# Output projection of the gated linear attention moved from fp32 matmuls to three-term float32r hi/lo products, with buffers rearranged to hold the splits

A Trainium2 kernel in raw Bass, reviewed for correctness before it was run.

## The reference

~~~python
import numpy as np
import jax
import jax.numpy as jnp
def _softmax(x, axis=-1):
    return jax.nn.softmax(x, axis=axis)
def _gelu(x):
    return jax.nn.gelu(x, approximate=True)
def _silu(x):
    return jax.nn.silu(x)
def _sigmoid(x):
    return jax.nn.sigmoid(x)
def _layernorm(x, axis=-1, eps=1e-05):
    m = jnp.mean(x, axis=axis, keepdims=True)
    v = jnp.var(x, axis=axis, keepdims=True)
    return (x - m) / jnp.sqrt(v + eps)
def _scatter_add(tgt, idx, src, axis=0):
    return tgt.at[idx].add(src)
def _segment_sum(src, seg, n):
    return jax.ops.segment_sum(src, seg, n)
kernel_name = 'mk_perceiver_d1_seqx_r4_82156e'
def setup_inputs(seed: int=0):
    np.random.seed(seed)
    _w = jnp.asarray
    def _rec_inputs():
        import jax
        import jax.numpy as jnp
        _rk = jax.random.key(seed)
        x = 0.0002417 + 0.9998 * jax.random.normal(jax.random.fold_in(_rk, 1), (64, 32, 256), jnp.float32)
        _lenS = 32 - jax.random.randint(jax.random.fold_in(_rk, 7), (64,), 0, max(1, 32 // 4) + 1, jnp.int32)
        _lenS2 = 257 - jax.random.randint(jax.random.fold_in(_rk, 8), (64,), 0, max(1, 257 // 4) + 1, jnp.int32)
        _ctx_1024P = jax.random.normal(jax.random.fold_in(_rk, 11), (64, 16, 256), jnp.float32)
        _ctx_1024c = jax.random.dirichlet(jax.random.fold_in(_rk, 511), 0.3 * jnp.ones((16,), jnp.float32), (64, 257))
        _ctx_1024t = jnp.einsum('bsk,bkd->bsd', _ctx_1024c, _ctx_1024P)
        _ctx_1024t = _ctx_1024t * jax.lax.rsqrt(jnp.mean(jnp.square(_ctx_1024t)) + 1e-12) * 0.953939
        ctx_1024 = 7.22013e-05 + 1.00017 * (_ctx_1024t + 0.3 * jax.random.normal(jax.random.fold_in(_rk, 611), (64, 257, 256), jnp.float32))
        return (x, ctx_1024)
    x, ctx_1024 = _rec_inputs()
    def _L0_xattn_setup():
        import jax, jax.numpy as jnp
        import numpy as np
        D_MODEL = 256
        B, S = (4, 512)
        key = jax.random.key(seed)
        ks = jax.random.split(key, 10)
        s = 1.0 / np.sqrt(D_MODEL)
        return {'k': jax.random.normal(ks[0], (B, S, D_MODEL), jnp.float32), 'v': jax.random.normal(ks[1], (B, S, D_MODEL), jnp.float32), 'q': jax.random.normal(ks[2], (B, S, D_MODEL), jnp.float32), 'Wk': jax.random.normal(ks[3], (D_MODEL, D_MODEL), jnp.float32) * s, 'Wv': jax.random.normal(ks[4], (D_MODEL, D_MODEL), jnp.float32) * s, 'bv': jnp.zeros((D_MODEL,), jnp.float32), 'Wq': jax.random.normal(ks[5], (D_MODEL, D_MODEL), jnp.float32) * s, 'bq': jnp.zeros((D_MODEL,), jnp.float32), 'Wo': jax.random.normal(ks[6], (D_MODEL, D_MODEL), jnp.float32) * s, 'bo': jnp.zeros((D_MODEL,), jnp.float32)}
    _L0_xattn_all = _L0_xattn_setup()
    _L0_xattn_in = {k: v for k, v in _L0_xattn_all.items() if k in ('Wk', 'Wv', 'bv', 'Wq', 'bq', 'Wo', 'bo')}
    del _L0_xattn_all
    def _L0_attn_setup():
        import jax, jax.numpy as jnp
        import numpy as np
        B, T, DIM = (2, 256, 256)
        H, D = (16, 64)
        key = jax.random.key(seed)
        k1, k2, k3, k4 = jax.random.split(key, 4)
        s = DIM ** (-0.5)
        return {'x': jax.random.normal(k1, (B, T, DIM), jnp.float32), 'w_qkv': jax.random.normal(k2, (DIM, 3 * H * D), jnp.float32) * s, 'w_gate': jax.random.normal(k3, (DIM, H * D), jnp.float32) * s, 'w_out': jax.random.normal(k4, (H * D, DIM), jnp.float32) * s}
    _L0_attn_all = _L0_attn_setup()
    _L0_attn_in = {k: v for k, v in _L0_attn_all.items() if k in ('w_qkv', 'w_gate', 'w_out')}
    del _L0_attn_all
    def _L0_ffn_setup():
        import jax, jax.numpy as jnp
        import numpy as np
        NUM_EXPERTS = 8
        TOP_K = 2
        DIM = 256
        HIDDEN = 1024
        B, S = (2, 256)
        key = jax.random.key(seed)
        k_x, k_g, k_1, k_2, k_3 = jax.random.split(key, 5)
        s_d = 1.0 / np.sqrt(DIM)
        s_h = 1.0 / np.sqrt(HIDDEN)
        return {'x': jax.random.normal(k_x, (B, S, DIM), dtype=jnp.float32), 'gate_w': jax.random.normal(k_g, (NUM_EXPERTS, DIM), dtype=jnp.float32) * s_d, 'w1': jax.random.normal(k_1, (NUM_EXPERTS, HIDDEN, DIM), dtype=jnp.float32) * s_d, 'w2': jax.random.normal(k_2, (NUM_EXPERTS, DIM, HIDDEN), dtype=jnp.float32) * s_h, 'w3': jax.random.normal(k_3, (NUM_EXPERTS, HIDDEN, DIM), dtype=jnp.float32) * s_d}
    _L0_ffn_all = _L0_ffn_setup()
    _L0_ffn_in = {k: v for k, v in _L0_ffn_all.items() if k in ('gate_w', 'w1', 'w2', 'w3')}
    del _L0_ffn_all
    return {'x': x, 'ctx_1024': ctx_1024, 'L0_xattn_Wk': _L0_xattn_in['Wk'], 'L0_xattn_Wv': _L0_xattn_in['Wv'], 'L0_xattn_bv': _L0_xattn_in['bv'], 'L0_xattn_Wq': _L0_xattn_in['Wq'], 'L0_xattn_bq': _L0_xattn_in['bq'], 'L0_xattn_Wo': _L0_xattn_in['Wo'], 'L0_xattn_bo': _L0_xattn_in['bo'], 'L0_attn_w_qkv': _L0_attn_in['w_qkv'], 'L0_attn_w_gate': _L0_attn_in['w_gate'], 'L0_attn_w_out': _L0_attn_in['w_out'], 'L0_ffn_gate_w': _L0_ffn_in['gate_w'], 'L0_ffn_w1': _L0_ffn_in['w1'], 'L0_ffn_w2': _L0_ffn_in['w2'], 'L0_ffn_w3': _L0_ffn_in['w3']}
def reference(x, ctx_1024, L0_xattn_Wk, L0_xattn_Wv, L0_xattn_bv, L0_xattn_Wq, L0_xattn_bq, L0_xattn_Wo, L0_xattn_bo, L0_attn_w_qkv, L0_attn_w_gate, L0_attn_w_out, L0_ffn_gate_w, L0_ffn_w1, L0_ffn_w2, L0_ffn_w3):
    import jax
    import jax.numpy as jnp
    def _L0_xattn_ref(k, v, q, Wk, Wv, bv, Wq, bq, Wo, bo):
        import jax, jax.numpy as jnp
        import numpy as np
        D_MODEL = 256
        B, S = (4, 512)
        kp = jnp.einsum('bsd,ed->bse', k, Wk)
        vp = jnp.einsum('bsd,ed->bse', v, Wv) + bv
        qp = jnp.einsum('bsd,ed->bse', q, Wq) + bq
        scale = 1.0 / jnp.sqrt(jnp.float32(kp.shape[-1]))
        scores = jnp.einsum('bqd,bkd->bqk', qp, kp) * scale
        probs = jax.nn.softmax(scores, axis=-1)
        ctx = jnp.einsum('bqk,bkd->bqd', probs, vp)
        return jnp.einsum('bqd,ed->bqe', ctx, Wo) + bo
    def _L0_attn_ref(x, w_qkv, w_gate, w_out):
        import jax, jax.numpy as jnp
        import numpy as np
        B, T, DIM = (2, 256, 256)
        H, D = (16, 64)
        b, t, c = x.shape
        qkv = (x @ w_qkv).reshape(b, t, 3, H, D)
        q, k, v = (qkv[:, :, 0], qkv[:, :, 1], qkv[:, :, 2])
        gate = jax.nn.sigmoid((x @ w_gate).reshape(b, t, H, D))
        q = jax.nn.elu(q) + 1.0
        k = jax.nn.elu(k) + 1.0
        k_cum = jnp.cumsum(k, axis=1)
        kv = jnp.cumsum(k[..., None, :] * v[..., :, None], axis=1)
        numerator = jnp.einsum('bthj,bthij->bthi', q, kv)
        denominator = jnp.einsum('bthj,bthj->bth', q, k_cum)
        out = numerator / (denominator[..., None] + 1e-06)
        out = out * gate
        return out.reshape(b, t, H * D) @ w_out
    def _L0_ffn_ref(x, gate_w, w1, w2, w3):
        import jax, jax.numpy as jnp
        import numpy as np
        NUM_EXPERTS = 8
        TOP_K = 2
        DIM = 256
        HIDDEN = 1024
        B, S = (2, 256)
        orig_shape = x.shape
        xt = x.reshape(-1, orig_shape[-1])
        scores = xt @ gate_w.T
        top_vals, top_idx = jax.lax.top_k(scores, TOP_K)
        top_w = jax.nn.softmax(top_vals, axis=-1)
        combine = jnp.einsum('tke,tk->te', jax.nn.one_hot(top_idx, NUM_EXPERTS, dtype=xt.dtype), top_w)
        h = jax.nn.silu(jnp.einsum('td,ehd->eth', xt, w1)) * jnp.einsum('td,ehd->eth', xt, w3)
        ye = jnp.einsum('eth,edh->etd', h, w2)
        y = jnp.einsum('te,etd->td', combine, ye)
        return y.reshape(orig_shape)
    x = x + _L0_xattn_ref(ctx_1024, ctx_1024, _layernorm(x, axis=-1), L0_xattn_Wk, L0_xattn_Wv, L0_xattn_bv, L0_xattn_Wq, L0_xattn_bq, L0_xattn_Wo, L0_xattn_bo)
    x = x + _L0_attn_ref(_layernorm(x, axis=-1), L0_attn_w_qkv, L0_attn_w_gate, L0_attn_w_out)
    x = x + _L0_ffn_ref(_layernorm(x, axis=-1), L0_ffn_gate_w, L0_ffn_w1, L0_ffn_w2, L0_ffn_w3)
    return x
_drawn_inputs = setup_inputs
def setup_inputs(seed=0):
    import zlib
    import numpy as np
    out = dict(_drawn_inputs(seed))
    spreads = {'L0_xattn_bv': (0.0, 0.1), 'L0_xattn_bq': (0.0, 0.1), 'L0_xattn_bo': (0.0, 0.1)}
    factors = {}
    for name, (base, spread) in spreads.items():
        noise = np.random.default_rng([zlib.crc32(name.encode()), seed]).standard_normal(out[name].shape)
        drawn = base * np.exp(spread * noise) if base else spread * noise
        out[name] = jnp.asarray(drawn.astype(out[name].dtype))
    for name, factor in factors.items():
        out[name] = (out[name] * factor).astype(out[name].dtype)
    return out
~~~

## The kernel before

This version passed the check below.

Parts that the change does not touch are left out, as marked.

~~~python
from contextlib import ExitStack
import numpy as np
import concourse.bass as bass
from concourse import mybir
F32 = mybir.dt.float32
F32R = mybir.dt.float32r
I32 = mybir.dt.int32
U32 = mybir.dt.uint32
ALU = mybir.AluOpType
ACT = mybir.ActivationFunctionType
AX = mybir.AxisListType
P = 128
B, T, D = 64, 32, 256
S = 257
DC = D // P
BT = P // T
NT = B // BT
KC = S // P
H, HD = 16, 64
HF = H * HD
FC = HF // P
E, HID = 8, 1024
HC = HID // P
TOP = 2
SLOT_TILES = (TOP * NT * P + E * (P - 1)) // P
SLOTS = SLOT_TILES * P
MAXT = NT
LN_EPS = 1e-5
DEN_EPS = 1e-6
C_ID = 0
C_MASK = C_ID + P
C_TWOS = C_MASK + T
C_LOW = C_TWOS + P
C_ONES = C_LOW + P
C_BATCH = C_ONES + P
C_IOTA = C_BATCH + BT
C_STEP = C_IOTA + E
C_TILE = C_STEP + MAXT
# ... lines 39 to 42 left out
C_END = C_EPS2 + 1
def constants():
# ... lines 45 to 59 left out
    return c
def wait(eng, sem, value):
    if isinstance(value, int) and value <= 0:
        return
    eng.wait_ge(sem, value)
def skewed(eng, step, first, lo, hi, last):
    for t in range(first, lo):
# ... lines 67 to 70 left out
    for t in range(hi, last):
        step(t, t % 2)
def valid(t, n):
    return not isinstance(t, int) or 0 <= t < n
def program(nc, a, out):
    with ExitStack() as ctx:
        build(nc, ctx, a, out)
def build(nc, ctx, a, out):
    BASE = 16512
    TOP_ADDR = 229344
    EXP_BYTES = 2 * DC * HID * 4
    W13_AT = TOP_ADDR - E * EXP_BYTES
    EARLY = 2
    LATE_AT = W13_AT + EARLY * EXP_BYTES
    slab = ctx.enter_context(nc.sbuf_tensor("slab", [P, (TOP_ADDR - BASE) // 4], F32))
    at = {"low": BASE, "late": LATE_AT}
    def place(name, shape, dtype=F32, where="low"):
        n = 4
        for d in shape[1:]:
            n *= d
        t = nc.alloc_sbuf_tensor_at(name, shape, dtype, offset=at[where])
        at[where] += (n + 31) // 32 * 32
        return t
    con = place("con", [P, C_END])
    bn6 = [place(f"bn6_{i}", [P, NT, 6]) for i in range(3)]
    mean = [place(f"mean{i}", [P, NT]) for i in range(3)]
    rstd = [place(f"rstd{i}", [P, NT]) for i in range(3)]
    half = place("half", [P, NT])
    sq = place("sq", [P, NT])
    eps = place("eps", [P, 1])
    tile_e = place("tile_e", [P, SLOT_TILES], I32)
    slot_row = place("slot_row", [P, SLOT_TILES], I32)
    slot_w = place("slot_w", [P, SLOT_TILES])
    experts_at = at["low"]
    x_all = place("x_all", [P, NT, D])
    gw = place("gw", [P, DC, E])
    w_out = place("w_out", [P, FC, D])
    shared = at["low"]
    w13 = nc.alloc_sbuf_tensor_at("w13", [P, E, 2, DC, HID], F32, offset=W13_AT)
    ident = con[:, C_ID:C_ID + P]
    ones = con[:, C_ONES:C_ONES + P]
    wa_hi = nc.alloc_sbuf_tensor_at("wa_hi", [P, DC, 4 * HF], F32R, offset=TOP_ADDR - 2 * DC * 4 * HF * 4)
    wa_lo = nc.alloc_sbuf_tensor_at("wa_lo", [P, DC, 4 * HF], F32R, offset=TOP_ADDR - DC * 4 * HF * 4)
    SW = 512
    NPIECE = DC * 4 * HF // SW
    assert NPIECE == NT
    wq = place("wq", [P, DC, D], where="late")
    wk = place("wk", [P, DC, D], where="late")
    wv = place("wv", [P, DC, D], where="late")
    wo = place("wo", [P, DC, D], where="late")
    stage = place("stage", [P, 2, SW], where="late")
    ctx_n = place("ctx_n", [P, 2, BT, KC, D], where="late")
    ctx_t = place("ctx_t", [P, 2, BT, DC, S])
    ctx_l = place("ctx_l", [BT, 2, D])
    bqc = place("bqc", [P, DC])
    bvc = place("bvc", [P, DC])
    bor = place("bor", [1, D])
    bvb = place("bvb", [P, DC, P])
    m_qk = place("m_qk", [P, DC, D])
    c_qk = place("c_qk", [P, DC])
    w_vo = place("w_vo", [P, DC, D])
    bias = place("bias", [P, D])
    xn = place("xn", [P, 2, D])
    xnT = place("xnT", [P, 2, DC, P])
    qkT = place("qkT", [P, 2, DC, P])
    mx = place("mx", [P, 2, 1])
    nmx = place("nmx", [P, 2, 1])
    rs = place("rs", [P, 2, 1])
    rrs = place("rrs", [P, 2, 1])
    prob = place("prob", [P, 2, S + 3])
    p_last = place("p_last", [P, 2, BT])
    pT = place("pT", [P, 2, KC, P])
    pTl = place("pTl", [BT, 2, P])
    cn = place("cn", [P, D])
    cT = place("cT", [P, DC, P])
    zero = place("zero", [P, D])
    assert at["low"] <= W13_AT and at["late"] <= TOP_ADDR - 2 * DC * 4 * HF * 4, (at, W13_AT)
    at["low"], at["late"] = shared, LATE_AT
    att = place("att", [P, 2, FC, 2, T], where="late")
    den = place("den", [P, 2, FC * 2 * T], where="late")
    neg = place("neg", [P, 2, 512], where="late")
    ex = place("ex", [P, 2, 512], where="late")
    xn2 = place("xn2", [P, 2, D], where="late")
    assert at["late"] <= TOP_ADDR - 2 * DC * 4 * HF * 4
    qT = place("qT", [P, FC, 2 * P])
    kT = place("kT", [P, FC, 2 * P])
    xT_hi = place("xT_hi", [P, DC, 2 * P], F32R)
    xT_lo = place("xT_lo", [P, DC, 2 * P], F32R)
    v_sb = place("v_sb", [P, 2, HF])
    goT = place("goT", [P, 2, FC, 2 * P])
    assert at["low"] <= W13_AT, (at, W13_AT)
    PC = 1024
    at["low"] = experts_at + 10 * PC * 4
    at["late"] = LATE_AT
    xn3 = place("xn3", [P, NT, D], where="late")
    assert at["late"] <= LATE_AT + EXP_BYTES
    xT3 = place("xT3", [P, 2, DC, P])
    IN_SLOTS = 4
    sc = place("sc", [P, NT, E])
    m8 = place("m8", [P, NT, 8])
    i8 = place("i8", [P, NT, 8], U32)
    i8f = place("i8f", [P, NT, 8])
    first = place("first", [P, NT, E])
    second = place("second", [P, NT, E])
    both = place("both", [P, NT, E])
    scan = [place(f"scan{i}", [P, NT + 8, E]) for i in range(2)]
    cmp = place("cmp", [P, E, MAXT])
    tiles = [place(f"tiles{i}", [P, 4 + E]) for i in range(2)]
    slot = place("slot", [P, NT, E])
    prod = place("prod", [P, NT, E])
    posf = place("posf", [P, TOP * NT])
    pos = place("pos", [P, TOP * NT], I32)
    pos_tile = place("pos_tile", [P, TOP * NT], I32)
    pos_in = place("pos_in", [P, TOP * NT], I32)
    tilef = place("tilef", [P, TOP * NT])
    inf = place("inf", [P, TOP * NT])
    top_w = place("top_w", [P, TOP, NT])
    cmp2 = place("cmp2", [P, SLOT_TILES, E])
    tef = place("tef", [P, SLOT_TILES])
    dv = place("dv", [P, NT])
    e1 = place("e1", [P, NT])
    in_tile = place("in_tile", [P, TOP * NT, SLOT_TILES])
    what = place("what", [P, TOP * NT, 2, SLOT_TILES])
    in_slot = place("in_slot", [P, IN_SLOTS, 4, P])
    spare = place("spare", [P, SLOT_TILES])
    assert at["low"] <= W13_AT, (at, W13_AT)
    at["low"] = experts_at
    w_hi = place("w_hi", [P, 6, PC], F32R)
    w_lo = place("w_lo", [P, 6, PC], F32R)
    xs_sb = place("xs_sb", [P, D])
    xh = place("xh", [P, DC, P], F32R)
    xl = place("xl", [P, DC, P], F32R)
    h_sb = place("h_sb", [P, HID])
    hh = place("hh", [P, HC, P], F32R)
    hl = place("hl", [P, HC, P], F32R)
    w2_sb = place("w2_sb", [P, HC, D])
    y_sb = place("y_sb", [P, D])
    assert at["low"] <= W13_AT, (at, W13_AT)
    ps = ctx.enter_context(nc.psum_tensor("ps", [P, 8, 512], F32))
    xn_d = nc.dram_tensor("xn_d", ((NT + 1) * P, D), F32, kind="Internal").ap()
    def sem(name):
        return ctx.enter_context(nc.semaphore(name))
    l_con, l_wx, l_wo, l_z = (sem(n) for n in ("l_con", "l_wx", "l_wo", "l_z"))
    XQ = 4
    l_x = [sem(f"l_x{q}") for q in range(XQ)]
    l_stage = [sem("l_stage0"), sem("l_stage1")]
    l_ctxT = [sem("l_ctxT0"), sem("l_ctxT1")]
    l_ctxN = [sem("l_ctxN0"), sem("l_ctxN1")]
    l_w13 = sem("l_w13")
    s_st, s_var, s_part, s_sqrt, s_rstd, s_bvb, s_mm, s_ev, s_zero, s_split_hi, s_split_lo = (
        sem(n) for n in ("s_st", "s_var", "s_part", "s_sqrt", "s_rstd", "s_bvb", "s_mm", "s_ev", "s_zero", "s_split_hi", "s_split_lo"))
    (x_ln, x_tr, x_xnT, x_qk, x_qkT, x_sc, x_max, x_nmax, x_exp, x_plast, x_pt, x_pT, x_pv, x_norm, x_ct, x_cT,
     x_out, x_bias, x_x1, x_bn) = (sem("x_" + n) for n in (
         "ln", "tr", "xnT", "qk", "qkT", "sc", "max", "nmax", "exp", "plast", "pt", "pT", "pv", "norm", "ct", "cT",
         "out", "bias", "x1", "bn"))
    (a_ln, a_tr, a_hi, a_lo, a_qk, a_neg, a_e, a_qku, a_gt, a_gtu, a_v, a_vu, a_sc, a_att, a_den, a_de, a_rec, a_norm,
     a_num, a_o, a_y, a_x2, a_bn) = (sem("a_" + n) for n in (
         "ln", "tr", "hi", "lo", "qk", "neg", "e", "qk_used", "gate", "gate_used", "v", "v_used", "sc", "att", "den",
         "de", "rec", "norm", "num", "o", "y", "x2", "bn"))
    g_ln, g_tr, g_xT, g_mm, g_sc, g_max, g_idx, r_step, r_d, r_e1, r_sum, r_in, r_tab, r_map, r_done = (
        sem(n) for n in ("g_ln", "g_tr", "g_xT", "g_mm", "g_sc", "g_max", "g_idx", "r_step", "r_d", "r_e1",
                         "r_sum", "r_in", "r_tab", "r_map", "r_done"))
    g_keep = sem("g_keep")
    o_init = sem("o_init")
    (f_xs, f_xtr, f_xh, f_xl, f_up, f_dn, f_uhi, f_ulo, f_dhi, f_dlo, f_silu, f_h, f_t, f_hh, f_hl, f_y,
     f_st) = (sem("f_" + n) for n in (
         "xs", "xtr", "xh", "xl", "up", "dn", "uhi", "ulo", "dhi", "dlo", "silu", "h", "t", "hh", "hl",
         "y", "st"))
    f_w2 = [sem("f_w2a"), sem("f_w2b")]
    block = ctx.enter_context(nc.Block())
    X_LO, X_HI = 4, 12
    @block.sync
    def _(sp):
        for buf, name in ((wq, "Wq"), (wk, "Wk"), (wv, "Wv"), (wo, "WoT")):
            sp.dma_start(buf[:, :, :], a[name].rearrange("(c p) n -> p c n", p=P)).then_inc(l_wx, 16)
        for buf, name in ((bqc, "bq"), (bvc, "bv"), (bor, "bo")):
            sp.dma_start(buf[:, :], a[name]).then_inc(l_wx, 16)
        sp.dma_start(con[:, :], a["con"]).then_inc(l_con, 16)
        for q in range(XQ):
            n = NT // XQ
            sp.dma_start(x_all[:, q * n:(q + 1) * n, :], a["x"][:, q * n:(q + 1) * n, :]).then_inc(l_x[q], 16)
        def load(t, p):
            if not valid(t, NT):
                return
            wait(sp, x_sc, t - 1)
            sp.dma_start(ctx_t[:, p, :, :, :].rearrange("p b c s -> p (b c s)"), a["ctxT"][t, :, :]).then_inc(l_ctxT[p], 16)
            wait(sp, x_pv, t - 1)
            sp.dma_start(ctx_n[:, p, :, :, :].rearrange("p b c d -> p (b c d)"), a["ctxN"][t, :, :]).then_inc(l_ctxN[p], 16)
            sp.dma_start(ctx_l[:, p, :], a["ctxL"][t, :, :]).then_inc(l_ctxN[p], 16)
            wait(sp, s_split_lo, t - 1)
            sp.dma_start(stage[:, p, :], a["w_a"][:, bass.ds(t * SW, SW)]).then_inc(l_stage[p], 16)
        for t in range(2):
            load(t, t)
        sp.dma_start(w_out[:, :, :], a["w_out"].rearrange("(c p) n -> p c n", p=P)).then_inc(l_wo, 16)
        sp.dma_start(gw[:, :, :], a["gate"].rearrange("(c p) n -> p c n", p=P)).then_inc(l_wo, 16)
        for t in range(2, X_LO):
            load(t, t % 2)
# ... lines 268 to 279 left out
        sp.wait_ge(a_num, NT // 2)
        sp.wait_ge(a_o, BT * NT // 2)
        for e in range(EARLY + 1, E // 2):
            load_expert(e)
        sp.wait_ge(a_x2, NT // 2)
        sp.dma_start(out[0:NT * P, :].rearrange("(t p) d -> p t d", p=P), x_all[:, :, :]).then_inc(o_init, 16)
        for q in range(XQ):
            sp.wait_ge(g_ln, (q + 1) * NT // XQ)
            ts = slice(q * NT // XQ, (q + 1) * NT // XQ)
            sp.dma_start(xn_d[ts.start * P:ts.stop * P, :].rearrange("(t p) d -> p t d", p=P), xn3[:, ts, :]).then_inc(g_keep, 16)
        sp.wait_ge(g_keep, 16 * XQ)
# ... lines 291 to 304 left out
    def _(pool):
# ... lines 306 to 312 left out
        with pool.Fori(0, NT // 2) as i:
            for p in range(2):
# ... lines 315 to 321 left out
                pool.tensor_tensor(lo_all[:, bass.ds(t * SW, SW)], stage[:, p, :],
                                   hi_all[:, bass.ds(t * SW, SW)].bitcast(F32), ALU.subtract).then_inc(s_split_lo, 1)
        def gather(t):
            if not valid(t, SLOT_TILES):
# ... lines 326 to 345 left out
    def _(pe):
        def mm3(dst, l_hi, l_lo, r_hi, r_lo, first, last):
            pe.matmul(dst, l_hi, r_hi, start=first, stop=False)
            pe.matmul(dst, l_hi, r_lo, start=False, stop=False)
# ... lines 350 to 446 left out
        NR = NT // 2
        def a_trs(r):
            if not valid(r, NR):
                return
            wait(pe, a_ln, 2 * r + 2)
            wait(pe, a_o, 4 * r - 4)
            for dc in range(DC):
                for s in range(2):
                    m = pe.transpose(ps[:, 7, dc * 2 * P + s * P:dc * 2 * P + (s + 1) * P],
                                     xn2[:, s, dc * P:(dc + 1) * P], ident)
            m.then_inc(a_tr, 1)
        def across(bank, f):
            for half in range(2):
                cols = slice(f + half * P, f + (half + 1) * P)
                for dc in range(DC):
                    m = mm3(ps[:, bank, half * 2 * P:(half + 1) * 2 * P], wa_hi[:, dc, cols], wa_lo[:, dc, cols],
                            xT_hi[:, dc, :], xT_lo[:, dc, :], dc == 0, dc == DC - 1)
            return m
# ... lines 465 to 475 left out
        def a_values(r):
            for n in range(4):
# ... lines 478 to 480 left out
                for dc in range(DC):
                    m = mm3(ps[:, n, :], xT_hi[:, dc, s * P:(s + 1) * P], xT_lo[:, dc, s * P:(s + 1) * P],
                            wa_hi[:, dc, f:f + 512], wa_lo[:, dc, f:f + 512], dc == 0, dc == DC - 1)
                m.then_inc(a_v, 1)
        def a_scores(r):
            wait(pe, a_qku, 8 * r + 8)
            wait(pe, a_o, 4 * r)
            for s in range(2):
                for c in range(FC):
                    for b in range(BT):
                        tok = slice(s * P + b * T, s * P + (b + 1) * T)
                        for h in range(2):
                            rows = slice(h * HD, (h + 1) * HD)
                            m = pe.matmul(ps[b * T:(b + 1) * T, 4 + h, (s * FC + c) * T:(s * FC + c + 1) * T],
                                          kT[rows, c, tok], qT[rows, c, tok], start=True, stop=True,
                                          tile_position=(h * HD, b * T))
            m.then_inc(a_sc, 1)
        def a_dens(r):
            wait(pe, a_att, 2 * r + 2)
            for s in range(2):
                pe.matmul(ps[:, 4 + s, :], con[:, C_TWOS:C_TWOS + P], att[:, s, :, :, :].rearrange("p c h t -> p (c h t)"),
                          start=True, stop=True).then_inc(a_den, 1)
        def a_nums(r):
            wait(pe, a_norm, 2 * r + 2)
            wait(pe, a_x2, r)
            wait(pe, a_vu, 4 * r + 4)
            for s in range(2):
                for c in range(FC):
                    for h in range(2):
                        for b in range(BT):
                            rows = slice(b * T, (b + 1) * T)
                            m = pe.matmul(ps[h * HD:(h + 1) * HD, 4 + b, (2 * c + s) * T:(2 * c + s + 1) * T],
                                          v_sb[rows, s, (2 * c + h) * HD:(2 * c + h + 1) * HD], att[rows, s, c, h, :],
                                          start=True, stop=True, tile_position=(b * T, h * HD))
            m.then_inc(a_num, 1)
        def a_proj(r, u):
            wait(pe, a_o, 4 * r + 4)
            for s in range(2):
                for c in range(FC):
                    m = pe.matmul(ps[:, 6, s * D:(s + 1) * D], goT[:, u, c, s * P:(s + 1) * P], w_out[:, c, :],
                                  start=c == 0, stop=c == FC - 1)
            m.then_inc(a_y, 1)
        def astep(r, u):
            now, before = valid(r, NR), valid(r - 1, NR)
            if now:
                wait(pe, a_lo, r + 1)
                a_qks(r, range(0, 2))
            if before:
                a_dens(r - 1)
            if now:
                a_qks(r, range(2, 8))
                a_gates(r)
            if before:
                a_nums(r - 1)
            if now:
                a_values(r)
            a_trs(r + 1)
            if before:
                a_proj(r - 1, 1 - u)
            if now:
                a_scores(r)
        a_trs(0)
        pe.wait_ge(s_split_lo, NPIECE)
        pe.wait_ge(l_wo, 32)
        for r in range(NR + 1):
            astep(r, r % 2)
        def gstep(t, p):
            if valid(t, NT):
                wait(pe, g_ln, t + 1)
                wait(pe, g_xT, t - 1)
                for dc in range(DC):
                    m = pe.transpose(ps[:, p, dc * P:(dc + 1) * P],
                                     xn3[:, t, dc * P:(dc + 1) * P], ident)
                m.then_inc(g_tr, 1)
            if valid(t - 1, NT):
                wait(pe, g_xT, t)
                wait(pe, g_sc, t - 2)
# ... lines 558 to 580 left out
        def up(t):
# ... lines 582 to 584 left out
            for c in range(4):
                wait(pe, f_silu if c % 2 == 0 else f_h, 2 * t - 1 + c // 2)
                wait(pe, f_ulo, 4 * t + c + 1)
                for dc in range(DC):
                    cols = slice(dc * 512, (dc + 1) * 512)
                    m = mm3(ps[:, c, :], xh[:, dc, :], xl[:, dc, :], w_hi[:, c, cols], w_lo[:, c, cols],
                            dc == 0, dc == DC - 1)
                m.then_inc(f_up, 1)
        def down(t):
# ... lines 594 to 597 left out
            for c in range(HC):
                half_ = c // (HC // 2)
                if c % (HC // 2) == 0:
                    wait(pe, f_dlo, 2 * t + half_ + 1)
                cols = slice(c % (HC // 2) * D, (c % (HC // 2) + 1) * D)
                m = mm3(ps[:, 7, 0:D], hh[:, c, :], hl[:, c, :], w_hi[:, 4 + half_, cols], w_lo[:, 4 + half_, cols],
                        c == 0, c == HC - 1)
                if c % (HC // 2) == HC // 2 - 1:
# ... lines 606 to 627 left out
    def _(act):
        act.wait_ge(s_mm, 1)
        act.activation(m_qk[:, :, :], ps[:, 0, :].rearrange("p (c d) -> p c d", c=DC), ACT.Copy).then_inc(s_ev, 1)
        act.wait_ge(s_mm, 2)
        act.activation(c_qk[:, :], ps[:, 1, 0:DC], ACT.Copy).then_inc(s_ev, 1)
        act.wait_ge(s_mm, 3)
        act.activation(w_vo[:, :, :], ps[:, 2, :].rearrange("p (c d) -> p c d", c=DC), ACT.Copy).then_inc(s_ev, 1)
        act.wait_ge(s_mm, 4)
        act.activation(bias[:, :], ps[:, 3, 0:D], ACT.Copy).then_inc(s_ev, 3)
        def deviation(n):
            act.wait_ge(s_var, n + 1)
            act.activation(rstd[n][:, :], rstd[n][:, :], ACT.Sqrt, bias=eps[:, 0:1]).then_inc(s_sqrt, 1)
        deviation(0)
        def xT_ev(t, p):
# ... lines 642 to 644 left out
            wait(act, x_qk, t - 1)
            act.activation(xnT[:, p, :, :], ps[:, 2, 0:D].rearrange("p (c d) -> p c d", c=DC), ACT.Copy).then_inc(x_xnT, 1)
        def qk_ev(t, p):
            if not valid(t, NT):
# ... lines 649 to 661 left out
        def pT_ev(t, p):
            if not valid(t, NT):
                return
            wait(act, x_pt, t + 1)
            wait(act, x_pv, t - 1)
            act.activation(pT[:, p, :, :], ps[:, 4, 0:KC * P].rearrange("p (c d) -> p c d", c=KC), ACT.Copy)
            act.activation(pTl[:, p, :], ps[0:BT, 4, KC * P:(KC + 1) * P], ACT.Copy).then_inc(x_pT, 1)
        def cT_ev(t, p):
            if not valid(t, NT):
                return
            wait(act, x_ct, t + 1)
            wait(act, x_out, t)
            act.activation(cT[:, :, :], ps[:, 6, 0:D].rearrange("p (c d) -> p c d", c=DC), ACT.Copy).then_inc(x_cT, 1)
        def xstep(t, p):
            xT_ev(t + 2, p)
            exp(t, p)
            qk_ev(t + 1, 1 - p)
            pT_ev(t, p)
            cT_ev(t - 1, 1 - p)
        skewed(act, xstep, -2, X_LO, X_HI, NT + 1)
        deviation(1)
        NR = NT // 2
        def a_hi_ev(r):
            if not valid(r, NR):
                return
            wait(act, a_tr, r + 1)
            wait(act, a_v, 4 * r)
            act.activation(xT_hi[:, :, :], ps[:, 7, :].rearrange("p (c d) -> p c d", c=DC), ACT.Copy).then_inc(a_hi, 1)
        def elu_parts(r, ns):
            for n in ns:
                wait(act, a_qk, 8 * r + n + 1)
                wait(act, a_e, 8 * r + n - 1)
                act.activation(neg[:, n % 2, :], ps[:, n % 4, :], ACT.Relu, scale=-1.0).then_inc(a_neg, 1)
                wait(act, a_neg, 8 * r + n + 1)
                wait(act, a_qku, 8 * r + n - 1)
                act.activation(ex[:, n % 2, :], neg[:, n % 2, :], ACT.Exp, scale=-1.0).then_inc(a_e, 1)
        def den_ev(r):
            for s in range(2):
                wait(act, a_den, 2 * r + s + 1)
                act.activation(den[:, s, :], ps[:, 4 + s, :], ACT.Identity, bias=con[:, C_EPS2:C_EPS2 + 1]).then_inc(a_de, 1)
        def astep(r, u):
            now, before = valid(r, NR), valid(r - 1, NR)
            if now:
                elu_parts(r, range(0, 2))
            if before:
                den_ev(r - 1)
            if now:
                elu_parts(r, range(2, 8))
                for n in range(4):
                    wait(act, a_gt, 4 * r + n + 1)
                    wait(act, a_y, r - 1)
                    act.activation(goT[:, u, 2 * n:2 * n + 2, :].rearrange("p c n -> p (c n)"), ps[:, n, :], ACT.Tanh,
                                   scale=0.5).then_inc(a_gtu, 1)
                for n in range(4):
                    s, j = n // 2, n % 2
                    wait(act, a_v, 4 * r + n + 1)
                    wait(act, a_num, r)
                    act.activation(v_sb[:, s, j * 512:(j + 1) * 512], ps[:, n, :], ACT.Copy).then_inc(a_vu, 1)
            a_hi_ev(r + 1)
        a_hi_ev(0)
        for r in range(NR + 1):
            astep(r, r % 2)
        deviation(2)
        def gstep(t, p):
            wait(act, g_tr, t + 1)
            wait(act, g_mm, t - 1)
            act.activation(xT3[:, p, :, :], ps[:, p, 0:D].rearrange("p (c d) -> p c d", c=DC), ACT.Copy).then_inc(g_xT, 1)
        skewed(act, gstep, 0, 4, NT, NT)
        act.wait_ge(r_d, 1)
        act.activation(e1[:, :], dv[:, :], ACT.Exp).then_inc(r_e1, 1)
        def up_hi(t, cs, e):
            if not valid(t, SLOT_TILES):
                return
            for c in cs:
                wait(act, f_up, 4 * (t - 1) + c + 1)
                act.activation(w_hi[:, c, :].rearrange("p (c n) -> p c n", c=DC),
                               w13[:, bass.ds(e, 1), c % 2, :, c // 2 * 512:(c // 2 + 1) * 512].rearrange("p a c n -> p (a c) n"),
                               ACT.Copy).then_inc(f_uhi, 1)
        def down_hi(t):
            if not valid(t, SLOT_TILES):
                return
            for c in range(2):
                wait(act, f_w2[c], 16 * (t + 1))
                wait(act, f_dn, 2 * (t - 1) + c + 1)
                src = w2_sb[:, c * HC // 2:(c + 1) * HC // 2, :].rearrange("p c d -> p (c d)")
                act.activation(w_hi[:, 4 + c, :], src, ACT.Copy).then_inc(f_dhi, 1)
        def silu(t, j):
            if not valid(t, SLOT_TILES):
                return
            wait(act, f_up, 4 * t + 2 * j + 1)
            wait(act, f_t, t)
            act.activation(h_sb[:, j * 512:(j + 1) * 512], ps[:, 2 * j, :], ACT.Silu).then_inc(f_silu, 1)
        def x_hi(t):
            if not valid(t, SLOT_TILES):
                return
            wait(act, f_xtr, t + 1)
            wait(act, f_up, 4 * t)
            act.activation(xh[:, :, :], ps[:, 6, 0:D].rearrange("p (c d) -> p c d", c=DC), ACT.Copy).then_inc(f_xh, 1)
        def y_ev(t):
            if not valid(t, SLOT_TILES):
# ... lines 762 to 765 left out
        def h_hi(t):
            if not valid(t, SLOT_TILES):
                return
            wait(act, f_t, t + 1)
            act.activation(hh[:, :, :], ps[:, 4:6, :].rearrange("p a (c d) -> p (a c) d", c=4), ACT.Copy).then_inc(f_hh, 1)
        def expert(t):
            return act.value_load(tile_e[0:1, bass.ds(t, 1)], min_val=0, max_val=E - 1) if valid(t, SLOT_TILES) else None
# ... lines 773 to 795 left out
    def _(dve):
# ... lines 797 to 800 left out
        def variance(n, done):
            even, odd = (lambda k: bn6[n][:, :, k]), (lambda k: bn6[n][:, :, 3 + k])
            dve.wait_ge(done, NT)
            dve.tensor_tensor(mean[n][:, :], even(1), odd(1), ALU.add).then_inc(s_part, 1)
            dve.tensor_tensor(half[:, :], even(1), odd(1), ALU.subtract).then_inc(s_part, 1)
            dve.tensor_tensor(rstd[n][:, :], even(2), odd(2), ALU.add).then_inc(s_part, 1)
            dve.wait_ge(s_part, 7 * n + 3)
# ... lines 808 to 817 left out
        def normed(dst, t, n, done):
            dve.tensor_scalar(dst, row(t), mean[n][:, bass.ds(t, 1)], rstd[n][:, bass.ds(t, 1)],
                              ALU.subtract, ALU.mult).then_inc(done, 1)
        dve.memset(eps[:, :], LN_EPS)
        for q in range(XQ):
# ... lines 823 to 874 left out
        NR = NT // 2
        def a_lns(r):
# ... lines 877 to 879 left out
            for s in range(2):
                normed(xn2[:, s, :], 2 * r + s, 1, a_ln)
        def a_lo_ev(r):
            if not valid(r, NR):
                return
            wait(dve, a_hi, r + 1)
            dve.tensor_tensor(xT_lo[:, :, :], ps[:, 7, :].rearrange("p (c d) -> p c d", c=DC), xT_hi[:, :, :].bitcast(F32),
                              ALU.subtract).then_inc(a_lo, 1)
        def masks(r):
            mask = con[:, C_MASK:C_MASK + T].rearrange("p (a b t) -> p a b t", a=1, b=1).to_broadcast([P, 2, FC, T])
            wait(dve, a_sc, r + 1)
            for h in range(2):
                dve.tensor_tensor(att[:, :, :, h, :], ps[:, 4 + h, :].rearrange("p (s c t) -> p s c t", s=2, c=FC), mask,
                                  ALU.mult).then_inc(a_att, 1)
        def elu(r, n):
            if not valid(r, NR):
                return
            wait(dve, a_e, 8 * r + n + 1)
            wait(dve, a_sc, r)
            dst = kT if n % 2 else qT
            dve.scalar_tensor_tensor(dst[:, n // 2 * 2:n // 2 * 2 + 2, :].rearrange("p c n -> p (c n)"), ps[:, n % 4, :], 0.0,
                                     ex[:, n % 2, :], ALU.max, ALU.add).then_inc(a_qku, 1)
        def recip(r, k):
            if not valid(r, NR):
                return
            s, half_ = k // 2, slice(k % 2 * 256, (k % 2 + 1) * 256)
            wait(dve, a_de, 2 * r + s + 1)
            dve.reciprocal(den[:, s, half_], den[:, s, half_]).then_inc(a_rec, 1)
        def norm_att(r):
            for s in range(2):
                wait(dve, a_rec, 4 * r + 2 * s + 2)
                a = att[:, s, :, :, :].rearrange("p c h t -> p (c h t)")
                dve.tensor_tensor(a, a, den[:, s, :], ALU.mult).then_inc(a_norm, 1)
        def gated(r, u):
            wait(dve, a_num, r + 1)
            for b in range(BT):
                g = goT[:, u, :, :].rearrange("p c (s b t) -> p (c s) b t", s=2, b=BT)[:, :, b, :]
                num = ps[:, 4 + b, :].rearrange("p (n t) -> p n t", t=T)
                dve.scalar_tensor_tensor(g, g, 1.0, num, ALU.add, ALU.mult).then_inc(a_o, 1)
        def x2(r):
            rows = x_all[:, bass.ds(2 * r, 2), :].rearrange("p a d -> p (a d)")
            wait(dve, a_y, r + 1)
            dve.tensor_tensor(rows, ps[:, 6, :], rows, ALU.add).then_inc(a_x2, 1)
        def astep(r, u):
            before = valid(r - 1, NR)
            if before:
                masks(r - 1)
            elu(r, 0)
            elu(r, 1)
            recip(r - 1, 0)
            elu(r, 2)
            recip(r - 1, 1)
            elu(r, 3)
            elu(r, 4)
            recip(r - 1, 2)
            elu(r, 5)
            elu(r, 6)
            recip(r - 1, 3)
            elu(r, 7)
            if before:
                norm_att(r - 1)
            a_lns(r + 1)
            if before:
                gated(r - 1, 1 - u)
            a_lo_ev(r + 1)
            if before:
                x2(r - 1)
                wait(dve, a_x2, r)
                for s in range(2):
                    stats_of(2 * (r - 1) + s, 2, a_bn)
        dve.wait_ge(s_split_lo, NPIECE)
        dve.wait_ge(l_z, 32)
        a_lns(0)
        a_lo_ev(0)
        for r in range(NR + 1):
            astep(r, r % 2)
        def up_lo(t, cs, e):
            if not valid(t, SLOT_TILES):
                return
            for c in cs:
                wait(dve, f_uhi, 4 * t + c + 1)
                dve.tensor_tensor(w_lo[:, c, :].rearrange("p (c n) -> p c n", c=DC),
                                  w13[:, bass.ds(e, 1), c % 2, :, c // 2 * 512:(c // 2 + 1) * 512].rearrange("p a c n -> p (a c) n"),
                                  w_hi[:, c, :].bitcast(F32).rearrange("p (c n) -> p c n", c=DC), ALU.subtract).then_inc(f_ulo, 1)
        def expert(t):
            return dve.value_load(tile_e[0:1, bass.ds(t, 1)], min_val=0, max_val=E - 1) if valid(t, SLOT_TILES) else None
        variance(2, a_bn)
        def g_lns(t, p):
            if not valid(t, NT):
                return
            normed(xn3[:, bass.ds(t, 1), :].rearrange("p a d -> p (a d)"), t, 2, g_ln)
        def pick(t, p):
            if not valid(t, NT):
                return
            wait(dve, g_mm, t + 1)
            dve.tensor_copy(sc[:, bass.ds(t, 1), :].rearrange("p a n -> p (a n)"), ps[:, 2 + p, 0:E]).then_inc(g_sc, 1)
        def gstep(t, p):
            g_lns(t + 2, p)
            pick(t, p)
        skewed(dve, gstep, -2, 4, NT - 2, NT)
        dve.wait_ge(g_sc, NT)
        for t in range(NT):
# ... lines 982 to 987 left out
        def link(m):
            steps[0] += 1
            m.then_inc(r_step, 1)
            dve.wait_ge(r_step, steps[0])
        dve.tensor_tensor(dv[:, :], m8[:, :, 1], m8[:, :, 0], ALU.subtract).then_inc(r_d, 1)
        link(dve.tensor_copy(i8f[:, :, :], i8[:, :, :]))
        iota = con[:, C_IOTA:C_IOTA + E].rearrange("p (a e) -> p a e", a=1).to_broadcast([P, NT, E])
# ... lines 995 to 1044 left out
        for k in range(TOP):
            half_ = slice(k * NT, (k + 1) * NT)
            dve.tensor_tensor(what[:, half_, 0, :], in_tile[:, half_, :],
                              con[:, C_ID1:C_ID1 + NT].rearrange("p (t a) -> p t a", a=1).to_broadcast([P, NT, SLOT_TILES]),
# ... lines 1049 to 1061 left out
        def down_lo(t):
            if not valid(t, SLOT_TILES):
                return
            for c in range(2):
                wait(dve, f_dhi, 2 * t + c + 1)
                src = w2_sb[:, c * HC // 2:(c + 1) * HC // 2, :].rearrange("p c d -> p (c d)")
                dve.tensor_tensor(w_lo[:, 4 + c, :], src, w_hi[:, 4 + c, :].bitcast(F32), ALU.subtract).then_inc(f_dlo, 1)
        def times(t, j):
            if not valid(t, SLOT_TILES):
                return
            wait(dve, f_up, 4 * t + 2 * j + 2)
            wait(dve, f_silu, 2 * t + j + 1)
            cols = slice(j * 512, (j + 1) * 512)
            dve.tensor_tensor(h_sb[:, cols], h_sb[:, cols], ps[:, 2 * j + 1, :], ALU.mult).then_inc(f_h, 1)
        def x_lo(t):
# ... lines 1077 to 1079 left out
            dve.tensor_tensor(xl[:, :, :], ps[:, 6, 0:D].rearrange("p (c d) -> p c d", c=DC), xh[:, :, :].bitcast(F32),
                              ALU.subtract).then_inc(f_xl, 1)
        def h_lo(t):
            if not valid(t, SLOT_TILES):
                return
            wait(dve, f_hh, t + 1)
            dve.tensor_tensor(hl[:, :, :], ps[:, 4:6, :].rearrange("p a (c d) -> p (a c) d", c=4), hh[:, :, :].bitcast(F32),
                              ALU.subtract).then_inc(f_hl, 1)
        def fstep(t):
            e = expert(t + 1)
# ... lines 1090 to 1104 left out
def kernel(x, ctx_1024, L0_xattn_Wk, L0_xattn_Wv, L0_xattn_bv, L0_xattn_Wq, L0_xattn_bq, L0_xattn_Wo, L0_xattn_bo,
# ... lines 1106 to 1110 left out
    arrays = {
# ... lines 1112 to 1120 left out
        "w_a": np.concatenate([np.asarray(L0_attn_w_qkv), np.asarray(L0_attn_w_gate)], axis=1)
                 .reshape(DC, P, 4 * HF).transpose(1, 0, 2).reshape(P, DC * 4 * HF),
        "w_out": np.asarray(L0_attn_w_out),
        "gate": np.asarray(L0_ffn_gate_w).T,
        "w13": np.stack([w1, w3], axis=1).reshape(E, 2, HID, DC, P).transpose(0, 4, 1, 3, 2).reshape(E, P, 2 * DC * HID),
# ... lines 1126 to 1129 left out
    for name, value in arrays.items():
        value = np.ascontiguousarray(value)
        ins[f"in_{name}"] = value
        args[name] = nc.dram_tensor(f"in_{name}", value.shape, F32, kind="ExternalInput").ap()
    out = nc.dram_tensor("out_x", ((NT + 1) * P, D), F32, kind="ExternalOutput").ap()
# ... lines 1135 to 1138 left out
~~~

## The change

The projection by `w_out` ran as plain fp32 matmuls; the change runs it as `mm3` on float32r hi/lo pairs, like the other large products in the kernel. The weights are split once at the end of step 0, with `goh` as scratch and the rounded weights written back over `w_out` as `w_out_hi`. In each round ScalarE rounds the gated output into `goh`, and VectorE writes the remainder over `goT` as `gol`. To make room in the late area, `xn2` moves to the low area and `w_out_lo` and `goh` take its place.

~~~diff
--- before.py
+++ after.py
@@ -103,8 +103,9 @@
     slot_w = place("slot_w", [P, SLOT_TILES])
     experts_at = at["low"]
     x_all = place("x_all", [P, NT, D])
     gw = place("gw", [P, DC, E])
+    w_out_hi = nc.alloc_sbuf_tensor_at("w_out_hi", [P, FC, D], F32R, offset=at["low"])
     w_out = place("w_out", [P, FC, D])
     shared = at["low"]
     w13 = nc.alloc_sbuf_tensor_at("w13", [P, E, 2, DC, HID], F32, offset=W13_AT)
     ident = con[:, C_ID:C_ID + P]
@@ -149,16 +150,19 @@
     att = place("att", [P, 2, FC, 2, T], where="late")
     den = place("den", [P, 2, FC * 2 * T], where="late")
     neg = place("neg", [P, 2, 512], where="late")
     ex = place("ex", [P, 2, 512], where="late")
-    xn2 = place("xn2", [P, 2, D], where="late")
+    w_out_lo = place("w_out_lo", [P, FC, D], F32R, "late")
+    goh = place("goh", [P, FC, 2 * P], F32R, "late")
     assert at["late"] <= TOP_ADDR - 2 * DC * 4 * HF * 4
     qT = place("qT", [P, FC, 2 * P])
     kT = place("kT", [P, FC, 2 * P])
     xT_hi = place("xT_hi", [P, DC, 2 * P], F32R)
     xT_lo = place("xT_lo", [P, DC, 2 * P], F32R)
     v_sb = place("v_sb", [P, 2, HF])
+    gol = nc.alloc_sbuf_tensor_at("gol", [P, 2, FC, 2 * P], F32R, offset=at["low"])
     goT = place("goT", [P, 2, FC, 2 * P])
+    xn2 = place("xn2", [P, 2, D])
     assert at["low"] <= W13_AT, (at, W13_AT)
     PC = 1024
     at["low"] = experts_at + 10 * PC * 4
     at["late"] = LATE_AT
@@ -226,8 +230,9 @@
     (a_ln, a_tr, a_hi, a_lo, a_qk, a_neg, a_e, a_qku, a_gt, a_gtu, a_v, a_vu, a_sc, a_att, a_den, a_de, a_rec, a_norm,
      a_num, a_o, a_y, a_x2, a_bn) = (sem("a_" + n) for n in (
          "ln", "tr", "hi", "lo", "qk", "neg", "e", "qk_used", "gate", "gate_used", "v", "v_used", "sc", "att", "den",
          "de", "rec", "norm", "num", "o", "y", "x2", "bn"))
+    a_gh, a_gl, a_wh, a_wl, a_wr = (sem("a_" + n) for n in ("gate_hi", "gate_lo", "w_out_hi", "w_out_lo", "w_out_round"))
     g_ln, g_tr, g_xT, g_mm, g_sc, g_max, g_idx, r_step, r_d, r_e1, r_sum, r_in, r_tab, r_map, r_done = (
         sem(n) for n in ("g_ln", "g_tr", "g_xT", "g_mm", "g_sc", "g_max", "g_idx", "r_step", "r_d", "r_e1",
                          "r_sum", "r_in", "r_tab", "r_map", "r_done"))
     g_keep = sem("g_keep")
@@ -513,13 +518,15 @@
                                           v_sb[rows, s, (2 * c + h) * HD:(2 * c + h + 1) * HD], att[rows, s, c, h, :],
                                           start=True, stop=True, tile_position=(b * T, h * HD))
             m.then_inc(a_num, 1)
         def a_proj(r, u):
-            wait(pe, a_o, 4 * r + 4)
+            wait(pe, a_gl, 4 * r + 4)
+            wait(pe, a_wr, 4)
             for s in range(2):
+                rows = slice(s * P, (s + 1) * P)
                 for c in range(FC):
-                    m = pe.matmul(ps[:, 6, s * D:(s + 1) * D], goT[:, u, c, s * P:(s + 1) * P], w_out[:, c, :],
-                                  start=c == 0, stop=c == FC - 1)
+                    m = mm3(ps[:, 6, s * D:(s + 1) * D], goh[:, c, rows], gol[:, u, c, rows], w_out_hi[:, c, :], w_out_lo[:, c, :],
+                            c == 0, c == FC - 1)
             m.then_inc(a_y, 1)
         def astep(r, u):
             now, before = valid(r, NR), valid(r - 1, NR)
             if now:
@@ -694,8 +701,22 @@
                 act.activation(neg[:, n % 2, :], ps[:, n % 4, :], ACT.Relu, scale=-1.0).then_inc(a_neg, 1)
                 wait(act, a_neg, 8 * r + n + 1)
                 wait(act, a_qku, 8 * r + n - 1)
                 act.activation(ex[:, n % 2, :], neg[:, n % 2, :], ACT.Exp, scale=-1.0).then_inc(a_e, 1)
+        def pair(t, n):
+            return t[:, 2 * n:2 * n + 2, :].rearrange("p c n -> p (c n)")
+        def w_out_round():
+            act.wait_ge(l_wo, 32)
+            for n in range(4):
+                act.activation(pair(goh, n), pair(w_out, n), ACT.Copy).then_inc(a_wh, 1)
+            for n in range(4):
+                act.wait_ge(a_wl, n + 1)
+                act.activation(pair(w_out_hi, n), pair(goh, n).bitcast(F32), ACT.Copy).then_inc(a_wr, 1)
+        def gated_hi(r, u):
+            wait(act, a_o, 4 * r + 4)
+            wait(act, a_y, r)
+            for n in range(4):
+                act.activation(pair(goh, n), pair(goT[:, u, :, :], n), ACT.Copy).then_inc(a_gh, 1)
         def den_ev(r):
             for s in range(2):
                 wait(act, a_den, 2 * r + s + 1)
                 act.activation(den[:, s, :], ps[:, 4 + s, :], ACT.Identity, bias=con[:, C_EPS2:C_EPS2 + 1]).then_inc(a_de, 1)
@@ -711,14 +732,20 @@
                     wait(act, a_gt, 4 * r + n + 1)
                     wait(act, a_y, r - 1)
                     act.activation(goT[:, u, 2 * n:2 * n + 2, :].rearrange("p c n -> p (c n)"), ps[:, n, :], ACT.Tanh,
                                    scale=0.5).then_inc(a_gtu, 1)
+                if before:
+                    gated_hi(r - 1, 1 - u)
                 for n in range(4):
                     s, j = n // 2, n % 2
                     wait(act, a_v, 4 * r + n + 1)
                     wait(act, a_num, r)
                     act.activation(v_sb[:, s, j * 512:(j + 1) * 512], ps[:, n, :], ACT.Copy).then_inc(a_vu, 1)
+            elif before:
+                gated_hi(r - 1, 1 - u)
             a_hi_ev(r + 1)
+            if r == 0:
+                w_out_round()
         a_hi_ev(0)
         for r in range(NR + 1):
             astep(r, r % 2)
         deviation(2)
@@ -915,8 +942,19 @@
             for b in range(BT):
                 g = goT[:, u, :, :].rearrange("p c (s b t) -> p (c s) b t", s=2, b=BT)[:, :, b, :]
                 num = ps[:, 4 + b, :].rearrange("p (n t) -> p n t", t=T)
                 dve.scalar_tensor_tensor(g, g, 1.0, num, ALU.add, ALU.mult).then_inc(a_o, 1)
+        def pair(t, n):
+            return t[:, 2 * n:2 * n + 2, :].rearrange("p c n -> p (c n)")
+        def gated_lo(r, u):
+            for n in range(4):
+                wait(dve, a_gh, 4 * r + n + 1)
+                dve.tensor_tensor(pair(gol[:, u, :, :], n), pair(goT[:, u, :, :], n), pair(goh, n).bitcast(F32), ALU.subtract).then_inc(a_gl, 1)
+        def w_out_lows():
+            for n in range(4):
+                dve.wait_ge(a_wh, n + 1)
+                dve.tensor_tensor(pair(w_out_lo, n), pair(w_out, n), pair(goh, n).bitcast(F32),
+                                  ALU.subtract).then_inc(a_wl, 1)
         def x2(r):
             rows = x_all[:, bass.ds(2 * r, 2), :].rearrange("p a d -> p (a d)")
             wait(dve, a_y, r + 1)
             dve.tensor_tensor(rows, ps[:, 6, :], rows, ALU.add).then_inc(a_x2, 1)
@@ -940,9 +978,12 @@
                 norm_att(r - 1)
             a_lns(r + 1)
             if before:
                 gated(r - 1, 1 - u)
+                gated_lo(r - 1, 1 - u)
             a_lo_ev(r + 1)
+            if r == 0:
+                w_out_lows()
             if before:
                 x2(r - 1)
                 wait(dve, a_x2, r)
                 for s in range(2):
~~~

## The check

The check is the build for the chip, then a run in the instruction-level simulator with its race detector on. The run must end, and the outputs must be finite and agree with the reference within bounds. The ways it can end:

A. it passes
B. a data race: two accesses to the same memory (SBUF, PSUM or DRAM) that nothing orders, a PSUM bank conflict among them
C. a semaphore race: a wait that different increments can meet, or an increment or clear that is not ordered with a wait and can change what the wait sees
D. deadlock or hang: instructions wait on each other for ever, whether the build finds the cycle, the simulator stops, or the run times out
E. NaN or inf turns up in an output or on the way
F. wrong values: finite, but they differ from the reference by more than the check allows
G. a read of memory that was never written or still holds another tile's data, or an access out of bounds
H. the build refuses the kernel: no space, an operand or instruction that the hardware rules do not allow, or a check of the builder such as low-precision accumulation
I. the chip stops the program with an error

## The review, before the run

**Addresses, late area.** `EXP_BYTES` is 2·2·1024·4 = 16384, `W13_AT` is 229344 − 131072 = 98272, and `LATE_AT` is 131040. `att`, `den`, `neg` and `ex` take 4096 bytes each and end at 147424. `w_out_lo` then covers 147424–155616 and `goh` covers 155616–163808. The assert bound is 229344 − 65536 = 163808, so the placement just fits.

Expert 3 of `w13` starts at 98272 + 3·16384 = 147424 and ends at 163808. It covers exactly the bytes of `w_out_lo` and `goh`.

**Least trusted place: the load of expert 3.** The sync engine is unchanged. It runs `sp.wait_ge(a_num, NT // 2)`, `sp.wait_ge(a_o, BT * NT // 2)`, then `for e in range(EARLY + 1, E // 2): load_expert(e)`, which is e = 3 only.
- `a_o` reaches 32 when `gated(7)` ends. Before the change only `xn2` lay in expert 3's bytes during attention, and its last transposes were long past, so this wait was enough.
- Now the last round starts using those bytes at that same count. `gated_hi(7)` waits `a_o` 4·7+4 = 32 and then writes `goh`.
- `gated_lo(7)` then reads `goh`, and `a_proj(7)` reads `goh` and `w_out_lo` until `a_y` = 8.
- The DMA write of expert 3 is released by the same `a_o` value, and nothing orders it against these accesses. The later `sp.wait_ge(a_x2, NT // 2)` would cover them, but it stands after the load.

The hidden sync lines before these waits could help only if they already waited for the end of `a_proj(7)`, for example through `a_y` or `a_x2`. That would make the two visible waits pointless. This is a write against both reads and writes in SBUF.

**Low area.** From `shared`, the cross-attention buffers end at +40288, `goT` spans +28672 to +45056, and `xn2` spans +45056 to +47104. `xn2` overlaps no cross-attention buffer. The area ends some 5 KB below `W13_AT` for a constant table of about 700 columns. The later overlap with `in_slot` comes long after the last `a_trs`.

**`w_out` split.** ACT waits `l_wo` 32, which is two DMAs of 16. The chain is `a_wh` n+1 → DVE `w_out_lo` → `a_wl` n+1 → ACT overwrites pair n of `w_out`. Each pair has been read before it is overwritten, and PE waits `a_wr` 4. The first writes to `goh` and `w_out_lo` land on old `ctx_n`. ACT has already waited for the last `x_ct`, which follows the last `x_pv`. Safe.

**`goh` across rounds.** `gated_hi(r)` waits `a_y` r, so `a_proj(r-1)` has ended, and `gated_lo(r-1)` before it. For r = 0, ACT has waited `a_wl` 4 and, in step 1, its own later `a_neg`. Safe.

**`gol` over `goT`.** DVE overwrites pair n after `a_gh` 4r+n+1, and it does so in place. The Tanh of round r+2 waits `a_y` r+1. Safe.

**Counts and deadlock.** `a_gh` and `a_gl` rise by 4 per round. In step r, PE issues gates(r), then nums(r−1). ACT finishes its Tanh writes and then waits `a_o` 4r. DVE runs `gated`, then waits `a_gh`. PE's values(r) come after nums(r−1) and need only the Tanh evacuations. Step 8 reaches `gated_hi(7)` through the `elif`. No cycle.

**PSUM.** Bank 6 is written after `a_gl`, which follows `gated` on DVE. The two accumulation groups run one after the other, as before.

**Build and numerics.** `goh`, `gol`, `w_out_hi` and `w_out_lo` are written as F32R by ACT or DVE. Shapes are 128×128 against 128×256, and three-term products are already used elsewhere. Five more semaphores leave the total below the 256 on the core, of which some are reserved.

Chances: A 6%, B 85%, C 1%, D 1%, E 1%, F 3%, G 1%, H 2%, I 0%.
Forecast: B.

## The result

The version failed with a data race.

~~~text
RaceCondition: Single-core race (core 0)
WRITE(goh_107) without proper synchronization with prior op WRITE(w13_69) that updates l_w13 to 112, but this WRITE only waited on l_w13 >= 0. The prior op is SDMA packets on HWDGE queue of SP (qSPDynamicHW) engines 0,1,2,3,4,5,6,7,8,9,10,11,12,13,14,15 (#84 on engine 0).
Prior Instruction I-294 :  SP DMACopy wait:S[a_o]>=32 out=[dt.float32@w13_69_set+12288:[[32768, 128], [1, 4096]]] in=[dt.float32@in_w13_set+1572864:[[4096, 128], [1, 4096]]] queue=qSPDynamicHW mode=Copy oob_is_err=True cce_op=AluOpType.bypass single_packet=False ant_dge_precooked=True  update:S[l_w13]+=16
Current Instruction I-6692 : ACT Activation wait:S[a_y]>=7 out=[dt.float32r@goh_107_set:[[2048, 128], [1, 512]]] in=[dt.float32@goT_114_set+2048:[[4096, 128], [1, 512]], 0, 1, 0] func=ActivationFunctionType.Copy  update:S[a_gate_hi]++1
~~~

## The repair

A later version passed the same check. Against the failing version:

~~~diff
--- before.py
+++ after.py
@@ -277,19 +277,19 @@
             load(t, t % 2)
         def load_expert(e):
             sp.dma_start(w13[:, e, :, :, :].rearrange("p w c h -> p (w c h)"), a["w13"][e, :, :]).then_inc(l_w13, 16)
         for e in range(EARLY):
             load_expert(e)
         sp.wait_ge(a_v, 4 * NT // 2)
         for e in range(E // 2, E):
             load_expert(e)
         sp.wait_ge(a_num, NT // 2)
-        sp.wait_ge(a_o, BT * NT // 2)
+        sp.wait_ge(a_y, NT // 2)
         for e in range(EARLY + 1, E // 2):
             load_expert(e)
         sp.wait_ge(a_x2, NT // 2)
         sp.dma_start(out[0:NT * P, :].rearrange("(t p) d -> p t d", p=P), x_all[:, :, :]).then_inc(o_init, 16)
         for q in range(XQ):
             sp.wait_ge(g_ln, (q + 1) * NT // XQ)
             ts = slice(q * NT // XQ, (q + 1) * NT // XQ)
             sp.dma_start(xn_d[ts.start * P:ts.stop * P, :].rearrange("(t p) d -> p t d", p=P), xn3[:, ts, :]).then_inc(g_keep, 16)
         sp.wait_ge(g_keep, 16 * XQ)
~~~

## Why

**The fault.** The change moved new, longer-lived buffers into bytes that a DMA fills, and left the DMA's release condition as it was.

The late area places `w_out_lo` and `goh` after `ex`. The sizes put `w_out_lo` at 147424–155616 and `goh` at 155616–163808. Expert 3 of `w13` covers 98272 + 3·16384 = 147424 to 163808, which is exactly those two buffers. Before the change, `xn2` was the buffer of the linear attention stage there, and its last transposes (`a_trs(7)`, in step 6) were over before `a_o` could reach 32.

The sync engine kept these lines:
- `sp.wait_ge(a_num, NT // 2)`
- `sp.wait_ge(a_o, BT * NT // 2)`
- `for e in range(EARLY + 1, E // 2):`, which is e = 3 alone

`gated(7)` brings `a_o` to 4·8 = 32. The new `gated_hi(7)` waits for the same value, `wait(act, a_o, 4 * r + 4)` = 32. One count therefore releases both the DMA into expert 3 and ScalarE's write to `goh`, and no wait joins the two. `gated_lo(7)` reads `goh` after that, and `a_proj(7)` reads `goh` and `w_out_lo`.

**The message, counted out.** The prior write goes to `w13` at element 12288 = 3·4096, which is expert 3. It reads `in_w13` at 1572864 = 3·128·4096. It waits `S[a_o]>=32` and takes `l_w13` to 112 = 7·16, so it is the seventh expert load: two early ones, experts 4 to 7, then expert 3.

The current write waits `S[a_y]>=7`, which is `wait(act, a_y, r)` at r = 7. Its source is `goT` at element 2048, the second half, which agrees with step 8: u is 0 and `1 - u` is 1. Its target is `goh` at offset 0, so it is the first pair. The tool says this write "only waited on l_w13 >= 0": ScalarE had not waited for the DMA, and the DMA had not been made to wait for ScalarE.

**The repair.** The single changed line replaces `sp.wait_ge(a_o, BT * NT // 2)` by `sp.wait_ge(a_y, NT // 2)`. `a_y` reaches 8 when the last matmul of `a_proj(7)` completes.
- That product waited `a_gl` 4·7+4 = 32, so all of `gated_lo` had finished.
- `gated_lo` waits for each `a_gh`, so all writes to `goh` had finished.
- `gated_hi` waited `a_o` 32, so the old condition is implied.
- The reads of `goh` and `w_out_lo` are the matmuls that `a_y` itself closes.

This is a cure: every access to the two buffers now precedes the load. It adds no cycle, because the product that raises `a_y` to 8 does not depend on the load of expert 3. The rest of the hunk is context. It also shows that, from the first expert load down to these lines, the sync engine waits only for `a_v` (after experts 0 and 1, before experts 4 to 7), so nothing in that stretch supplied the missing order.

**Not settled.** The tool stopped at the first conflict, a write against a write on `goh`. The unordered reads of `goh` and `w_out_lo` follow from the code and were not reported. The cost in time of starting the load later is not shown.

## On a chip

It could do harm on a chip too: expert 3's weights could land in `goh` or `w_out_lo` before the last projection has read them, or the last round's `goh` writes could overwrite weights already loaded, and either can give wrong numbers, with nothing in the kernel to report it. This rests on the code, where no wait joins the two sides, and on the Trainium skill's page "Trainium Architecture — The Big Picture", which says engines run in parallel and are ordered only through semaphores. No run on a chip is shown.

## The review in hindsight

The review forecast B and named the conflict that the tool reported: the load of expert 3 against `gated_hi(7)`, both released by `a_o` = 32. The deciding step was to compute the addresses of the rearranged late buffers, compare them with each expert's range in `w13`, and then ask which semaphore value frees the bytes now, where it had been enough for `xn2` before.

It left one condition open, that sync lines not printed might already wait for `a_y` or `a_x2`, and judged that unlikely because the two visible waits would then have no purpose. The repair's context bears this out: the only wait that its hunk prints before them is on `a_v`. The run stopped at the first conflict, so it did not by itself confirm the places called safe; the later version passing the check is consistent with them.

## What to carry to other kernels

When a buffer is placed by hand in bytes that a later DMA fills, compute its range and find the wait that releases that DMA, even if the DMA's own lines do not change. That wait must follow the last access of the new tenant, and a count that was right for the old tenant may be the very count that starts the new one's work. Prefer to wait on the semaphore of the last reader, here `a_y` raised by the final matmul, after checking that it implies the earlier conditions and that every other access to those bytes is ordered before it.
